# A change to a kernel

A Trainium2 kernel in raw Bass. Each change is traced through the code before it is run; then its result is given, and at the end why.

## The inputs

From the reference program:

~~~python
kernel_name = 'mk_perceiver_d2_seqx_r4_59ca26'
~~~

The reference program's inputs, by name, type and shape:

~~~text
x: float32 [4, 256, 256]
ctx_1024: float32 [4, 4096, 256]
mask_BxSxS2_ik1: int32 [4, 256, 4096]
L0_xattn_Wq: float32 [1024, 256]
L0_xattn_bq: float32 [1024]
L0_xattn_Wk: float32 [1024, 256]
L0_xattn_bk: float32 [1024]
L0_xattn_Wv: float32 [1024, 256]
L0_xattn_bv: float32 [1024]
L0_xattn_Wo: float32 [256, 1024]
L0_xattn_bo: float32 [256]
L0_attn_in_w: float32 [1024, 256]
L0_attn_conv_w: float32 [512, 1, 4]
L0_attn_conv_b: float32 [512]
L0_attn_xproj_w: float32 [48, 512]
L0_attn_dt_w: float32 [512, 16]
L0_attn_dt_b: float32 [512]
L0_attn_A_log: float32 [512, 16]
L0_attn_D: float32 [512]
L0_attn_out_w: float32 [256, 512]
L0_ffn_norm_gamma: float32 [256]
L0_ffn_slot_norm_gamma: float32 [256]
L0_ffn_slot_embeds: float32 [8, 128, 256]
L0_ffn_w1: float32 [8, 256, 1024]
L0_ffn_b1: float32 [8, 1024]
L0_ffn_w2: float32 [8, 1024, 256]
L0_ffn_b2: float32 [8, 256]
L1_xattn_Wq: float32 [256, 256]
L1_xattn_bq: float32 [256]
L1_xattn_Wk: float32 [256, 256]
L1_xattn_bk: float32 [256]
L1_xattn_Wv: float32 [256, 256]
L1_xattn_bv: float32 [256]
L1_xattn_Wo: float32 [256, 256]
L1_xattn_bo: float32 [256]
L1_attn_Wq: float32 [256, 256]
L1_attn_bq: float32 [256]
L1_attn_Wk: float32 [256, 256]
L1_attn_bk: float32 [256]
L1_attn_Wv: float32 [256, 256]
L1_attn_bv: float32 [256]
L1_attn_Wo: float32 [256, 256]
L1_attn_bo: float32 [256]
L1_ffn_w_gate: float32 [768, 256]
L1_ffn_w_up: float32 [768, 256]
L1_ffn_w_down: float32 [256, 768]
~~~

## The kernel

This version passes the check below. Parts that the changes do not touch are left out, as marked.

~~~python
from contextlib import ExitStack
import concourse.bass as bass
from concourse import mybir
F32 = mybir.dt.float32
F32R = mybir.dt.float32r
BF16 = mybir.dt.bfloat16
I32 = mybir.dt.int32
ALU = mybir.AluOpType
ACT = mybir.ActivationFunctionType
AX = mybir.AxisListType
RED = bass.bass_isa.ReduceOp
P = 128
BANK = 512
B = 4
S = 256
D = 256
S2 = 4096
KD = D // P
QT = S // P
NT = B * QT
TOK = B * S
LN_EPS = 1e-5
XN_DH = 16
XN_HEADS = 4
XN_GROUPS = D // XN_DH // XN_HEADS
class Stage:
    def __init__(self, k, name):
        self.sem = k.ctx.enter_context(k.nc.semaphore(name))
        self.count = 0
    def by(self, instruction, step=1):
        instruction.then_inc(self.sem, step)
        self.count += step
        return (self, self.count)
class Kernel:
    def __init__(self, nc, ctx, dram, out):
        self.nc, self.ctx, self.dram, self.out = nc, ctx, dram, out
        self.seen = {}
        self.pe, self.act, self.dve, self.pool, self.sp = nc.tensor, nc.scalar, nc.vector, nc.gpsimd, nc.sync
        self.stages = {}
    def sb(self, name, shape, dt=F32, *, scope=None):
        return (scope or self.ctx).enter_context(self.nc.sbuf_tensor(name, shape, dt))
    def stage(self, name):
        if name not in self.stages:
            self.stages[name] = Stage(self, name)
        return self.stages[name]
    def load(self, name, dst, src, queue=None, after=()):
        queue = queue or self.sp
        self.wait(queue, *after)
        return self.stage(name).by(queue.dma_start(dst, src), 16)
    def wait(self, engine, *marks):
        for mark in marks:
            if mark is None:
                continue
            stage, value = mark
            if self.seen.get((id(engine), stage), 0) < value:
                engine.wait_ge(stage.sem, value)
                self.seen[(id(engine), stage)] = value
def setup(k):
    k.X = k.sb("x_residual", [P, NT, D])
    k.PS = k.ctx.enter_context(k.nc.psum_tensor("psum", [P, 8, BANK], F32))
    k.bank_free = [None] * 8
    k.ident = k.sb("identity", [P, P])
# ... lines 63 to 70 left out
    cleared = consts.by(k.pool.memset(k.eps[:], LN_EPS))
    k.wait(k.pool, cleared)
    k.consts_ready = consts.by(k.pool.affine_select(
        out=k.ident[:], in_=k.ident[:], compare_op=ALU.not_equal, fill=1.0, base=0, pattern=[[-1, P]],
# ... lines 75 to 108 left out
def layer_norm(k, banks):
    ln = k.stage("ln_dve")
    for t in range(NT):
        k.wait(k.dve, k.x_ready[t])
        stats = ln.by(k.dve.bn_stats(k.stats[:, t, :], k.X[:, t, :]))
    k.wait(k.dve, stats)
    for t in range(NT):
        var = ln.by(k.dve.bn_aggr(k.mv[:, t, :], k.stats[:, t, :]))
    k.wait(k.act, var)
    root = k.stage("ln_act").by(k.act.activation(k.std[:], k.mv[:, :, 1], ACT.Sqrt, bias=k.eps[:, 0:1]))
    k.wait(k.dve, root)
    rstd = ln.by(k.dve.reciprocal(k.rstd[:], k.std[:]))
    k.wait(k.dve, rstd, var)
    k.y_ready = [ln.by(k.dve.tensor_scalar(k.Y[:, t, :], k.X[:, t, :], k.mv[:, t, 0:1], k.rstd[:, t:t + 1],
                                           ALU.subtract, ALU.mult)) for t in range(NT)]
    k.yt_ready = transposed(k, "yt", k.Y, k.y_ready, k.YT, banks)
def cross_attention_wide(k):
    DH, MASKED = 1024, -2.0 ** 15
    HK, CH = DH // P, S2 // BANK
    JC = BANK // P
    PIECES = 4
    scale = DH ** -0.5
    d = k.dram
    with ExitStack() as scope:
        def sb(name, shape, dt=F32):
            return k.sb("xw_" + name, shape, dt, scope=scope)
# ... lines 135 to 139 left out
        E = sb("scores", [P, 2, S2])
        wq, wk, wv, wo = (E[:, n // 2, n % 2 * HK * D:(n % 2 + 1) * HK * D].rearrange("p (k d) -> p k d", k=HK)
                          for n in range(4))
        ET = sb("weights_transposed", [P, 2, JC, P])
        A, M = sb("a", [P, KD, D]), sb("m", [P, KD, D])
        cq, u = sb("cq", [P, KD]), sb("u", [P, KD])
        small = sb("small", [P, 2, NT])
# ... lines 147 to 154 left out
        for name, tile in (("L0_xattn_Wq", wq), ("L0_xattn_Wk", wk)):
            w_in.append(k.load("xw_" + name, tile, d[name].rearrange("(k p) d -> p k d", p=P)))
        for name, tile in (("L0_xattn_bq", bq), ("L0_xattn_bk", bk), ("L0_xattn_bv", bv)):
            w_in.append(k.load("xw_" + name, tile[:], d[name], k.act))
        bo_in = k.load("xw_bo", bo[:], d["L0_xattn_bo"].rearrange("(a d) -> a d", a=1).partition_broadcast(P), k.act)
        ct_in, cn_in, mask_in = {}, {}, {}
        def load_ctxT(b, c, after=()):
            ct_in[b, c] = k.load(f"xw_ctxT{c}", ctxT[:, c, :, :],
                                 d["ctxT"][b].rearrange("(k p) s -> p k s", p=P)[:, :, c * BANK:(c + 1) * BANK],
                                 after=after)
        def load_ctxN(b, c, after=()):
            cn_in[b, c] = k.load(f"xw_ctxN{c}", ctxN[:, c, :, :],
                                 d["ctx_1024"][b, c * BANK:(c + 1) * BANK, :].rearrange("(j p) d -> p j d", p=P),
                                 after=after)
        def load_mask(i, after=()):
            mask_in[i] = k.load(f"xw_mask{i % 2}", mask[:, i % 2, :],
                                d["mask_BxSxS2_ik1"][i // QT, (i % QT) * P:(i % QT + 1) * P, :], after=after)
# ... lines 172 to 185 left out
        def folded(bank, left, right, out, after):
            k.wait(k.pe, k.bank_free[bank], *after)
            for c in range(KD):
                for h in range(HK):
                    last = k.pe.matmul(k.PS[:, bank, c * D:(c + 1) * D], left[:, h, c * P:(c + 1) * P], right[:, h, :],
                                       start=(h == 0), stop=(h == HK - 1))
            there = pe.by(last)
            k.wait(k.dve, there)
            k.bank_free[bank] = prep.by(k.dve.tensor_copy(out[:], k.PS[:, bank, :].rearrange("p (c n) -> p c n", c=KD)))
            return k.bank_free[bank]
# ... lines 196 to 208 left out
        n = 0
        for half in range(TOK // BANK):
            for c in range(KD):
                bank = 6 + n % 2
# ... lines 213 to 226 left out
        k.wait(k.dve, pe.by(last), vec_done)
        c_done = k.bank_free[5] = prep.by(k.dve.tensor_scalar(small[:, 0, :], k.PS[:, 5, 0:NT], beta[:, 0:1], -scale,
                                                              ALU.add, ALU.mult))
        k.wait(k.dve, c_done)
        fill_done = prep.by(k.dve.tensor_scalar(fill[:], small[:, 0, :], MASKED, None, ALU.add))
        M_done = folded(4, wv, wo, M, (wv_in, wo_in))
        k.wait(k.pe, k.bank_free[5], wide)
        for h in range(HK):
            last = k.pe.matmul(k.PS[:, 5, 0:D], bvB[:, h, :], wo[:, h, :], start=(h == 0), stop=(h == HK - 1))
        k.wait(k.dve, pe.by(last), bo_in)
        row = k.bank_free[5] = prep.by(k.dve.tensor_tensor(rowC[:], k.PS[:, 5, 0:D], bo[:], ALU.add))
        k.wait(k.pool, row, k.y_ready[NT - 1])
        plus = k.stage("xw_plus_pool")
        x_plus = [plus.by(k.pool.tensor_tensor(k.X[:, t, :], k.X[:, t, :], rowC[:], ALU.add)) for t in range(NT)]
        s_pe, s_dve, s_act = k.stage("xw_scores_pe"), k.stage("xw_scores_dve"), k.stage("xw_fill_act")
        t_pe, e_act = k.stage("xw_transposed_pe"), k.stage("xw_exp_act")
        t_act, t_dve = k.stage("xw_et_act"), k.stage("xw_et_dve")
        z_pe, z_act, z_dve = k.stage("xw_z_pe"), k.stage("xw_z_act"), k.stage("xw_z_dve")
        E_free, exp_done, scores_read = [A_done, row], {}, {}
        peaks_done, peak_done, exp_piece = {}, {}, {}
        S_BANKS, T_BANKS, Z_BANK, ZT_BANK, O_BANK = (0, 1, 2), (3, 4), 5, 6, 7
        ET_free = [None, None]
        count = {"s": 0, "t": 0}
        def scores(i):
            b = i // QT
            k.wait(k.act, E_free[i % 2], fill_done)
            filled = s_act.by(k.act.activation(E[:, i % 2, :], k.zero[:, 0:1].to_broadcast([P, S2]), ACT.Identity,
                                               bias=fill[:, i:i + 1]))
            for c in range(CH):
# ... lines 256 to 261 left out
                there = s_pe.by(last)
                if i % QT == QT - 1 and b + 1 < B:
                    load_ctxT(b + 1, c, after=(there,))
                k.wait(k.dve, there, filled, mask_in[i])
# ... lines 266 to 272 left out
        def exponentials(i, piece):
            if piece == 0:
                k.wait(k.dve, peaks_done[i])
                peak_done[i] = s_dve.by(k.dve.tensor_reduce(neg[:, i:i + 1], peaks[:, i % 2, :], AX.X, ALU.max,
                                                            negate=True))
            k.wait(k.act, peak_done[i], scores_read.get(i - 2))
            part = E[:, i % 2, piece * S2 // PIECES:(piece + 1) * S2 // PIECES]
            exp_done[i] = exp_piece[i, piece] = e_act.by(k.act.activation(
                part, part, ACT.Exp, bias=neg[:, i:i + 1], accum_out=sums[:, i % 2, piece:piece + 1]))
        def reciprocal_sum(i):
            k.wait(k.dve, exp_done[i])
            k.wait(k.dve, s_dve.by(k.dve.tensor_reduce(total[:, i:i + 1], sums[:, i % 2, :], AX.X, ALU.add)))
            scores_read[i] = s_dve.by(k.dve.reciprocal(rinv[:, i:i + 1], total[:, i:i + 1]))
        def weighted(i):
            b = i // QT
            et_ready = {}
            def turn(c):
                bank, slot = T_BANKS[c % 2], c % 2
                k.wait(k.pe, k.bank_free[bank], exp_piece[i, c * PIECES // CH])
                for j in range(JC):
                    at = c * BANK + j * P
                    last = k.pe.transpose(k.PS[:, bank, j * P:(j + 1) * P], E[:, i % 2, at:at + P], k.ident[:])
                there = t_pe.by(last)
                if c == CH - 1:
# ... lines 297 to 303 left out
            for c in range(CH):
# ... lines 305 to 307 left out
                for j in range(JC):
                    last = k.pe.matmul(k.PS[:, Z_BANK, 0:D], ET[:, c % 2, j, :], ctxN[:, c, j, :],
                                       start=(c + j == 0), stop=(c == CH - 1 and j == JC - 1))
                there = ET_free[c % 2] = z_pe.by(last)
                if i % QT == QT - 1 and b + 1 < B:
                    load_ctxN(b + 1, c, after=(there,))
                if i + 1 < NT and c >= CH - 2 - PIECES and c < CH - 2:
                    exponentials(i + 1, c - (CH - 2 - PIECES))
                if c == 1:
# ... lines 317 to 320 left out
            for c in range(KD):
                last = k.pe.transpose(k.PS[:, ZT_BANK, c * P:(c + 1) * P], z[:, c * P:(c + 1) * P], k.ident[:])
            z_free[0] = z_pe.by(last)
            k.wait(k.dve, z_free[0], zt_free[0])
# ... lines 325 to 331 left out
            k.x_ready[i] = k.bank_free[O_BANK] = z_dve.by(
                k.dve.tensor_tensor(k.X[:, i, :], k.X[:, i, :], k.PS[:, O_BANK, 0:D], ALU.add))
        z_free, zt_free = [None], [None]
        for i in range(NT):
# ... lines 336 to 343 left out
def mixer(k):
    DI, N, RANK, TAPS = 512, 16, 16, 4
    DT, PAD = DI // P, TAPS - 1
    HALF = 2 * S
    NQ = 2
    NU = N // NQ
    DECAYS, STATES = 3, 5
    AHEAD, BEHIND = 2, 2
    d = k.dram
    with ExitStack() as scope:
        def sb(name, shape, dt=F32):
            return k.sb("mx_" + name, shape, dt, scope=scope)
        out_w = sb("out_w", [P, DT, D])
        conv_w, conv_b = sb("conv_w", [P, DT, TAPS]), sb("conv_b", [P, DT])
        dt_w, dt_b = sb("dt_w", [P, DI]), sb("dt_b", [P, DT])
        A, skip = sb("a", [P, DT, N]), sb("skip", [P, DT])
        Bb, Cb = sb("b_all_channels", [P, N, HALF]), sb("c_all_channels", [P, N, HALF])
        in_w = Bb[:].rearrange("p n t -> p (n t)")[:, 0:2 * KD * DI].rearrange("p (k n) -> p k n", k=KD)
        xproj = Bb[:, N - 1, :].rearrange("p (k n) -> p k n", k=DT)
        xpad = Cb[:].rearrange("p n t -> p (n t)")[:, 0:2 * B * (PAD + S)].rearrange("p (a b s) -> p a b s", a=2, b=B)
        U = sb("u", [P, DT, TOK])
        gate = [k.Y[:].rearrange("p t d -> p (t d)")[:, i * TOK:(i + 1) * TOK] for i in range(2)]
        gate += [k.YT[:, 0, :], k.YT[:, 1, :]]
        delta = sb("delta", [P, DT, TOK])
        du = sb("du", [P, 2, HALF])
        xdbl = sb("dt_b_c", [P, TOK])
        decay, state = sb("decay", [P, DECAYS, NQ, HALF]), sb("state", [P, STATES, NQ, HALF])
        clear = k.stage("mx_clear")
        clear.by(k.pool.memset(xproj, 0.0))
        clear.by(k.pool.memset(dt_w[:], 0.0))
        cleared = clear.by(k.pool.memset(xpad[:, :, :, 0:PAD], 0.0))
        in_ready = k.load("mx_in_w", in_w, d["L0_attn_in_wT"].rearrange("(k p) n -> p k n", p=P))
        small = []
        for name, tile in (("conv_w", conv_w), ("conv_b", conv_b), ("dt_b", dt_b), ("D", skip), ("A_log", A)):
            small.append(k.load("mx_" + name, tile[:], d["L0_attn_" + name], k.act))
        small.append(k.load("mx_xproj", xproj[:, :, 0:RANK + 2 * N], d["L0_attn_xproj_wT"].rearrange(
            "(k p) n -> p k n", p=P), after=(cleared,)))
        small.append(k.load("mx_dt_w", dt_w[0:RANK, :], d["L0_attn_dt_wT"]))
        out_ready = k.load("mx_out_w", out_w[:], d["L0_attn_out_wT"].rearrange("(k p) n -> p k n", p=P))
        layer_norm(k, [0, 1, 2, 3])
        pe, act, dve, pool = (k.stage("mx_" + n) for n in ("pe", "act", "dve", "pool"))
        turn = [0]
        def bank():
            turn[0] += 1
            return (0, 1, 4, 5)[turn[0] % 4]
        context = context_projection(k, sb, (2, 3, 6, 7))
        def fill_in(pieces):
            for _ in range(pieces):
                next(context, None)
        xpad_free = [None, None]
        u_ready, gate_ready = [], []
        yt = [m for half in k.yt_ready for m in half]
        for m in range(2 * DT):
            slot = m % 2
            copied, held = [], []
            for half in range(2):
                b = bank()
                held.append(b)
                k.wait(k.pe, in_ready, k.bank_free[b], *yt)
                for kd in range(KD):
# ... lines 404 to 406 left out
                if m < DT:
                    k.wait(k.act, there, cleared, xpad_free[slot])
                    k.bank_free[b] = act.by(k.act.copy(xpad[:, slot, 2 * half:2 * half + 2, PAD:],
                                                       k.PS[:, b, :].rearrange("p (b s) -> p b s", b=2)))
                    copied.append(k.bank_free[b])
            if m == 2 * DT - 2:
                late = held
# ... lines 414 to 419 left out
            for mm, half, b in gates:
                k.wait(k.act, there)
                k.bank_free[b] = act.by(k.act.activation(gate[mm - DT][:, half * BANK:(half + 1) * BANK],
                                                         k.PS[:, b, :], ACT.Silu))
                gate_ready.append(k.bank_free[b])
            if m < DT:
                u = U[:, m, :].rearrange("p (b s) -> p b s", b=B)
                k.wait(k.dve, *copied, *small)
                tap = dve.by(k.dve.tensor_scalar(u, xpad[:, slot, :, 0:S], conv_w[:, m, 0:1], conv_b[:, m:m + 1],
                                                 ALU.mult, ALU.add))
                for j in range(1, TAPS):
                    k.wait(k.dve, tap)
                    tap = dve.by(k.dve.scalar_tensor_tensor(u, xpad[:, slot, :, j:j + S], conv_w[:, m, j:j + 1], u,
                                                            ALU.mult, ALU.add))
                xpad_free[slot] = tap
                k.wait(k.act, tap)
                u_ready.append(act.by(k.act.activation(U[:, m, :], U[:, m, :], ACT.Silu)))
                fill_in(2)
        fill_in(4)
        for half in range(2):
            b = bank()
            k.wait(k.pe, k.bank_free[b], *u_ready, *small)
            for m in range(DT):
                last = k.pe.matmul(k.PS[:, b, :], xproj[:, m, :], U[:, m, half * BANK:(half + 1) * BANK],
                                   start=(m == 0), stop=(m == DT - 1))
            k.wait(k.dve, pe.by(last))
            xdbl_ready = k.bank_free[b] = dve.by(k.dve.tensor_copy(xdbl[:, half * BANK:(half + 1) * BANK],
                                                                   k.PS[:, b, :]))
        k.wait(k.act, *small)
        k.wait(k.dve, act.by(k.act.activation(A[:], A[:], ACT.Exp)))
        A_ready = dve.by(k.dve.tensor_scalar(A[:], A[:], -1.0, None, ALU.mult))
        delta_ready = []
        for m in range(DT):
            lo = 4 * (m % 2)
            fill_in(2)
            e, w, lw = (Cb[:, N - 2 * (3 * (m % 2) + i + 1):N - 2 * (3 * (m % 2) + i), :].rearrange("p a t -> p (a t)")
                        for i in range(3))
            x = k.PS[:, lo:lo + 2, :].rearrange("p a t -> p (a t)")
            k.wait(k.pe, k.bank_free[lo], k.bank_free[lo + 1], xdbl_ready)
            for half in range(2):
                last = k.pe.matmul(k.PS[:, lo + half, :], dt_w[:, m * P:(m + 1) * P],
                                   xdbl[:, half * BANK:(half + 1) * BANK], start=True, stop=True)
            there = pe.by(last)
            k.wait(k.act, there, *delta_ready[m - 2:m - 1])
            size = act.by(k.act.activation(e, x, ACT.Abs, bias=dt_b[:, m:m + 1]))
            k.wait(k.act, size)
            e_done = act.by(k.act.activation(e, e, ACT.Exp, scale=-1.0))
            k.wait(k.dve, there, size)
            relu = dve.by(k.dve.tensor_scalar(delta[:, m, :], x, dt_b[:, m:m + 1], 0.0, ALU.add, ALU.max))
            k.bank_free[lo] = k.bank_free[lo + 1] = relu
            k.wait(k.dve, e_done)
            w_done = dve.by(k.dve.tensor_scalar(w, e, 1.0, None, ALU.add))
            k.wait(k.act, w_done)
            ln_done = act.by(k.act.activation(lw, w, ACT.Ln))
            k.wait(k.dve, ln_done, w_done)
            rest = dve.by(k.dve.scalar_tensor_tensor(w, w, 1.0, e, ALU.subtract, ALU.subtract))
            k.wait(k.dve, rest, relu)
            full = dve.by(k.dve.tensor_tensor(lw, lw, w, ALU.subtract))
            k.wait(k.dve, full)
            delta_ready.append(dve.by(k.dve.tensor_tensor(delta[:, m, :], delta[:, m, :], lw, ALU.add)))
        spread_pe, spread_act = k.stage("mx_spread_pe"), k.stage("mx_spread_act")
        decay_act, decay_pool = k.stage("mx_decay_act"), k.stage("mx_decay_pool")
        in_pool, scan_dve, out_dve = k.stage("mx_in_pool"), k.stage("mx_scan_dve"), k.stage("mx_out_dve")
        sum_pe, gated = k.stage("mx_sum_pe"), k.stage("mx_gated_dve")
        spread_ready, in_used, out_used = {}, {}, {}
        def spread(half, q):
            for n in range(q * NQ, (q + 1) * NQ):
                for row, dst, used in ((RANK + n, Bb, in_used.get(q)), (RANK + N + n, Cb, out_used.get(q))):
                    b = turn[0] % 2
                    turn[0] += 1
                    k.wait(k.pe, k.bank_free[b], xdbl_ready)
                    there = spread_pe.by(k.pe.matmul(k.PS[:, b, :], k.ident[:, row:row + 1].to_broadcast([P, P]),
                                                     xdbl[:, half * HALF:(half + 1) * HALF], start=True, stop=True))
                    k.wait(k.act, there, used, *delta_ready)
                    spread_ready[half, q] = k.bank_free[b] = spread_act.by(k.act.copy(dst[:, n, :], k.PS[:, b, :]))
        units = [(half, m, q) for half in range(2) for m in range(DT) for q in range(NU)]
        decay_free, state_free, du_ready, decay_ready = [None] * DECAYS, [None] * STATES, {}, {}
        in_done, C_ready, G_ready = {}, {}, {}
        def prepare(i):
            half, m, q = units[i]
            tokens = slice(half * HALF, (half + 1) * HALF)
            if q == 0:
                k.wait(k.pool, delta_ready[m], *u_ready, in_done.get(i - NU - 1))
                du_ready[half, m] = in_pool.by(k.pool.tensor_tensor(du[:, m % 2, :], delta[:, m, tokens],
                                                                    U[:, m, tokens], ALU.mult))
            k.wait(k.act, A_ready, delta_ready[m], delta_ready[-1], decay_free[i % DECAYS])
            for j in range(NQ):
                exped = decay_act.by(k.act.activation(decay[:, i % DECAYS, j, :], delta[:, m, tokens], ACT.Exp,
                                                      scale=A[:, m, q * NQ + j:q * NQ + j + 1]))
            k.wait(k.pool, exped)
            starts = decay[:, i % DECAYS, :, :].rearrange("p n (b s) -> p n b s", b=2)[:, :, :, 0]
            decay_ready[i] = decay_pool.by(k.pool.memset(starts, 0.0))
            k.wait(k.pool, du_ready[half, m], spread_ready[half, q], state_free[i % STATES])
            in_done[i] = in_used[q] = in_pool.by(k.pool.tensor_tensor(
                state[:, i % STATES, :, :], du[:, m % 2, None, :].to_broadcast([P, NQ, HALF]),
                Bb[:, q * NQ:(q + 1) * NQ, :], ALU.mult))
        def recur(i):
            half, m, q = units[i]
            h = state[:, i % STATES, :, :]
            flat = h.rearrange("p n t -> p (n t)")
            k.wait(k.dve, in_done[i], decay_ready[i])
            scanned = scan_dve.by(k.dve.tensor_tensor_scan(flat, decay[:, i % DECAYS, :, :].rearrange("p n t -> p (n t)"),
                                                           flat, 0.0, ALU.mult, ALU.add))
            decay_free[i % DECAYS] = scanned
            k.wait(k.dve, scanned, spread_ready[half, q])
            out = out_used[q] = out_dve.by(k.dve.tensor_tensor(h, h, Cb[:, q * NQ:(q + 1) * NQ, :], ALU.mult))
            C_ready[i] = out
        def total(i):
            half, m, q = units[i]
            out = C_ready[i]
            acc = 4 + (i // NU) % 2
            k.wait(k.pe, out, k.bank_free[acc])
            for j in range(NQ):
                last = k.pe.matmul(k.PS[:, acc, :], k.ident[:], state[:, i % STATES, j, :], start=(q + j == 0),
                                   stop=(q == NU - 1 and j == NQ - 1))
            summed = state_free[i % STATES] = sum_pe.by(last)
            if q == NU - 1:
                tokens = slice(half * HALF, (half + 1) * HALF)
                k.wait(k.dve, summed, du_ready[half, m], *gate_ready)
                y = gated.by(k.dve.scalar_tensor_tensor(U[:, m, tokens], U[:, m, tokens], skip[:, m:m + 1],
                                                        k.PS[:, acc, :], ALU.mult, ALU.add))
                k.bank_free[acc] = y
                k.wait(k.dve, y)
                G_ready[half, m] = gated.by(k.dve.tensor_tensor(U[:, m, tokens], U[:, m, tokens], gate[m][:, tokens],
                                                                ALU.mult))
        for q in range(NU):
            spread(0, q)
        for i in range(-AHEAD, len(units) + BEHIND):
            new = i + AHEAD
            if 0 <= new < len(units):
                if units[new][0] == 1 and units[new][1] == 0:
                    spread(1, units[new][2])
                prepare(new)
            if 0 <= i < len(units):
                fill_in(1)
                recur(i)
                fill_in(1)
            if 0 <= i - BEHIND:
                total(i - BEHIND)
        fill_in(len(units) * 4)
        done = k.stage("mx_out_pe")
        for t in range(NT):
            b = 6 + t % 2
            k.wait(k.pe, out_ready, k.bank_free[b], *(G_ready[t * P // HALF, m] for m in range(DT)))
            for m in range(DT):
                last = k.pe.matmul(k.PS[:, b, 0:D], U[:, m, t * P:(t + 1) * P], out_w[:, m, :], start=(m == 0),
                                   stop=(m == DT - 1))
            k.wait(k.dve, done.by(last))
            k.x_ready[t] = k.bank_free[b] = k.stage("mx_x_dve").by(
                k.dve.tensor_tensor(k.X[:, t, :], k.X[:, t, :], k.PS[:, b, 0:D], ALU.add))
    k.nc.all_engine_barrier()
def soft_moe(k):
    E, HID = 8, 1024
    HM = HID // P
    SLOTS = E * P
    NORM_MIN = 1e-12
    scale = float(D) ** 0.5
    d = k.dram
    with ExitStack() as scope:
        def sb(name, shape, dt=F32):
            return k.sb("moe_" + name, shape, dt, scope=scope)
# ... lines 581 to 585 left out
        b1, b2 = sb("b1", [P, E, HM]), sb("b2", [P, E, D])
        mix, mixT = sb("mix", [P, 2, SLOTS]), sb("mix_transposed", [P, E, TOK])
        mix_neg, mix_sum, mix_r = sb("mix_neg_max", [P, NT]), sb("mix_sum", [P, NT]), sb("mix_rsum", [P, NT])
        fill = sb("fill", [P, 2, TOK])
        fill_neg, fill_sum, fill_r = (sb(n, [P, E, B]) for n in ("fill_neg_max", "fill_sum", "fill_rsum"))
        fillT = sb("fill_transposed", [P, NT, P])
        slot_in = sb("slot_inputs", [P, 2, KD, B * P])
        H = sb("hidden", [P, HM, B * P])
        EO = sb("expert_out", [P, E, B, D])
# ... lines 595 to 601 left out
        def load_expert(e, h_done=None, eo_done=None):
            w1_in[e] = k.load(f"moe_w1_{e % 2}", w1[:, e % 2, :, :],
                              d["L0_ffn_w1"][e].rearrange("(k p) h -> p k h", p=P), after=(h_done,))
            w2_in[e] = k.load(f"moe_w2_{e % 2}", w2[:, e % 2, :, :],
                              d["L0_ffn_w2"][e].rearrange("(k p) n -> p k n", p=P), after=(eo_done,))
# ... lines 607 to 631 left out
        TURN, GO = (4, 5), (6, 7)
        turns, gos, hs = [0], [0], [0]
        def logits(stationary, moving, tile):
            k.wait(k.pe, k.bank_free[0], k.bank_free[1], *ready)
            for half in range(2):
                for kd in range(KD):
                    last = k.pe.matmul(k.PS[:, half, :], stationary[:, kd, tile * P:(tile + 1) * P],
                                       moving[:, kd, half * BANK:(half + 1) * BANK], start=(kd == 0), stop=(kd == KD - 1))
            return pe.by(last), k.PS[:, 0:2, :].rearrange("p a n -> p (a n)")
        def turned(sources, dst, after, dst_free, engine):
# ... lines 642 to 644 left out
            for j, src in enumerate(sources):
                last = k.pe.transpose(k.PS[:, bank, j * P:(j + 1) * P], src, k.ident[:])
            there = pe.by(last)
            k.wait(engine, there, *dst_free)
# ... lines 649 to 656 left out
        def mix_weights(t):
            there, L = logits(k.YT, slotsT, t)
            k.wait(k.dve, there)
            peak = dve.by(k.dve.tensor_reduce(mix_neg[:, t:t + 1], L, AX.X, ALU.max, negate=True))
            k.wait(k.act, peak, mix_free[t % 2])
            exped = act.by(k.act.activation(mix[:, t % 2, :], L, ACT.Exp, bias=mix_neg[:, t:t + 1],
                                            accum_out=mix_sum[:, t:t + 1]))
            k.bank_free[0] = k.bank_free[1] = mixed[t] = exped
            k.wait(k.dve, exped)
            mix_r_ready[t] = dve.by(k.dve.reciprocal(mix_r[:, t:t + 1], mix_sum[:, t:t + 1]))
        mix_r_ready = {}
        def mix_turned(t):
            for g in range(E // 4):
                there, mark = turned([mix[:, t % 2, e * P:(e + 1) * P] for e in range(4 * g, 4 * g + 4)],
                                     mixT[:, 4 * g:4 * g + 4, t * P:(t + 1) * P], (mixed[t],), (), k.dve)
                mixT_ready.append(mark)
            mix_free[t % 2] = there
        fill_free, filled, slot_ready = [None, None], {}, {}
        fillT_free, slot_in_free = [None], [None, None]
        fillT_ready = {}
        def fill_weights(e):
            there, L = logits(slotsT, k.YT, e)
            k.wait(k.dve, there)
            peak = dve.by(k.dve.tensor_reduce(fill_neg[:, e, :], L.rearrange("p (b s) -> p b s", b=B), AX.X, ALU.max,
                                              negate=True))
            k.wait(k.act, peak, fill_free[e % 2])
            for b in range(B):
# ... lines 684 to 691 left out
        def fill_turned(e):
            marks = []
            for g in range(NT // 4):
                there, mark = turned([fill[:, e % 2, t * P:(t + 1) * P] for t in range(4 * g, 4 * g + 4)],
                                     fillT[:, 4 * g:4 * g + 4, :], (filled[e],), (fillT_free[0],), k.dve)
                marks.append(mark)
            fill_free[e % 2] = there
            fillT_ready[e] = marks
# ... lines 700 to 729 left out
        def outputs(e, batches):
            for b in batches:
# ... lines 732 to 740 left out
                EO_ready[e, b] = k.bank_free[bank] = dve.by(k.dve.tensor_tensor(EO[:, e, b, :], k.PS[:, bank, 0:D],
                                                                                b2[:, e, :], ALU.add))
            H_free[0] = there
            return there
# ... lines 745 to 772 left out
def context_scratch(k):
    dram = k.nc.dram_tensor
    k.K_parts = dram("k_parts", (B, 3, D, S2), BF16, kind="Internal").ap()
    k.V_all = dram("v_all", (B, XN_GROUPS, P, S2 // P, XN_HEADS * XN_DH), F32, kind="Internal").ap()
    k.context_stored = {}
def split_words(k, hi_mark_stage, lo_mark_stage, x, hi, lo, hi_engine, lo_engine, after, free=()):
    k.wait(hi_engine, *after, *free)
    hi_done = hi_mark_stage.by(hi_engine.copy(hi, x) if hi_engine is k.act else hi_engine.tensor_copy(hi, x))
    k.wait(lo_engine, hi_done, *after, *free)
    return hi_done, lo_mark_stage.by(lo_engine.tensor_tensor(lo, x, hi.bitcast(F32), ALU.subtract))
def products(k, out, left, right, **group):
    terms = [(l[i], r[j]) for l, r in zip(left, right) for i, j in ((0, 0), (0, 1), (1, 0))]
    for n, (l, r) in enumerate(terms):
        last = k.pe.matmul(out, l, r, start=(n == 0), stop=(n == len(terms) - 1), **group)
    return last
def context_projection(k, sb, banks):
    CH, JC = S2 // BANK, BANK // P
# ... lines 790 to 796 left out
    V = sb("ctx_v", [P, XN_GROUPS, JC, XN_HEADS * XN_DH])
# ... lines 798 to 808 left out
    def fetch(i):
        if i >= len(chunks):
            return
        b, c = chunks[i]
        chunk_in[i] = k.load("ctx_chunk", ctxT[:], d["ctxT"][b].rearrange("(k p) s -> p k s", p=P)
                             [:, :, c * BANK:(c + 1) * BANK], after=chunk_free[0])
    def divide(i):
        split[i] = split_words(k, act, pool, ctxT[:], ctx2[:, i % 2, 0, :, :], ctx2[:, i % 2, 1, :, :], k.act, k.pool,
                               (chunk_in[i],), (words_free[i % 2],))
        chunk_free[0] = split[i]
    pending = []
    def advance():
        for steps in list(pending):
            steps.pop(0)()
            if not steps:
                pending.remove(steps)
    def k_piece(i, m, bank):
# ... lines 826 to 828 left out
        there = pe.by(products(k, x, [[wk2[:, a, kd, m * P:(m + 1) * P] for a in range(2)] for kd in range(KD)],
                               [[ctx2[:, i % 2, a, kd, :] for a in range(2)] for kd in range(KD)]))
        def rounded(n, there):
            k.wait(k.act, there, parts_free[slot] if n == 0 else None)
            return act.by(k.act.activation(parts[:, slot, n, :], x, ACT.Identity, bias=bk[:, m:m + 1]))
        state = [rounded(0, there)]
        def next_part(n):
            k.wait(k.pe, state[0])
            left = pe.by(k.pe.matmul(x, minus[:], parts[:, slot, n - 1, :], start=False, stop=True,
                                     skip_group_check=True))
            state[0] = rounded(n, left)
            if n == 2:
                k.bank_free[bank] = state[0]
                parts_free[slot] = k.context_stored["k", b, m, c] = k.load(
                    f"ctx_k_store{slot}", k.K_parts[b, :, m * P:(m + 1) * P, c * BANK:(c + 1) * BANK].rearrange(
                        "a p s -> p a s"), parts[:, slot, :, :], after=(state[0],))
# ... lines 845 to 853 left out
        there = words_free[i % 2] = pe.by(last)
# ... lines 855 to 880 left out
def cross_attention_narrow(k):
    G, HG, DH = XN_GROUPS, XN_HEADS, XN_DH
    W = 32
    KT = S2 // P
    STEPS = KT // 2
    PART_ROWS = 6 * DH
    ROWS = PART_ROWS + 3
    Q_PART, K_PART = (0, 1, 2, 0, 1, 0), (0, 0, 0, 1, 1, 2)
    HALVES = 2
    CH = S2 // BANK
    scale = DH ** -0.5
    d = k.dram
    Qd = k.nc.dram_tensor("q_parts", (3, D, TOK), BF16, kind="Internal").ap()
# ... lines 894 to 898 left out
    with ExitStack() as scope:
        def sb(name, shape, dt=F32):
            return k.sb("xn_" + name, shape, dt, scope=scope)
# ... lines 902 to 904 left out
        Q, K = sb("q_stack", [P, G * HG, TOK], BF16), sb("k_stack", [P, 2, HG, S2], BF16)
# ... lines 906 to 913 left out
        O, OT = sb("o", [P, QT, D]), sb("o_transposed", [P, KD, S])
# ... lines 915 to 928 left out
        def load_keys(n, half, after=()):
            b, g = groups[n]
            cols = slice(half * S2 // HALVES, (half + 1) * S2 // HALVES)
            stored = [k.context_stored["k", b, g * HG * DH // P, c] for c in range(CH)]
            for t in range(6):
                src = k.K_parts[b, K_PART[t], g * HG * DH:(g + 1) * HG * DH, cols].rearrange("(h i) s -> i h s", h=HG)
                K_in[n, half] = k.load(f"xn_keys{n % 2}{half}", K[t * DH:(t + 1) * DH, n % 2, :, cols], src,
                                       after=(*after, *stored))
        def load_values(n):
            b, g = groups[n]
            stored = [k.context_stored["v", b, c] for c in range(CH)]
            V_in[n] = k.load("xn_values", Vin[:], k.V_all[b, g], after=(Vin_free[0], *stored))
            k.wait(k.pool, V_in[n], V_free[n % 2], consts)
            V_ready[n] = Vin_free[0] = k.stage("xn_v_pool").by(k.pool.tensor_copy(
                V[:, n % 2, :, :, 0:DH], Vin[:].rearrange("p t (h n) -> p t h n", h=HG)))
        for half in range(HALVES):
# ... lines 945 to 952 left out
        for half in range(TOK // BANK):
# ... lines 954 to 976 left out
        MAX_BANKS, EXP_BANKS, ACC, MISC = (0, 1, 2), (3, 4, 5), 6, 7
        max_pe, max_dve = k.stage("xn_max_pe"), k.stage("xn_max_dve")
        exp_pe, exp_act = k.stage("xn_exp_pe"), k.stage("xn_exp_act")
        sum_pe, shift = k.stage("xn_sum_pe"), k.stage("xn_shift")
        out_pe, out_act, out_dve = k.stage("xn_out_pe"), k.stage("xn_out_act"), k.stage("xn_out_dve")
        turn = {"max": 0, "exp": 0}
        peaks_done, shift_ready, weights_ready, weights_free = {}, {}, {}, [None] * (2 * HG)
        def maxima(n, j, q, c):
            b, g = groups[n]
            bank = MAX_BANKS[turn["max"] % 3]
            turn["max"] += 1
            k.wait(k.pe, k.bank_free[bank], Q_in, K_in[n, c * HALVES // CH])
            there = max_pe.by(k.pe.matmul(
                k.PS[:, bank, :], Q[0:PART_ROWS, g * HG + j, b * S + q * P:b * S + (q + 1) * P],
                K[0:PART_ROWS, n % 2, j, c * BANK:(c + 1) * BANK], start=True, stop=True))
            k.wait(k.dve, there)
            peaks_done[n] = k.bank_free[bank] = max_dve.by(k.dve.tensor_reduce(
                peaks[:, n % 2, j, q, c:c + 1], k.PS[:, bank, :], AX.X, ALU.max))
# ... lines 995 to 1049 left out
        O_free, OT_free, sums_free = [None], [None], [None]
        def normalised(n, summed):
            b, g = groups[n]
            V_free[n % 2] = summed
            k.wait(k.act, summed, sums_free[0])
            copied = k.bank_free[ACC] = out_act.by(k.act.copy(sums[:], k.PS[:, ACC, 0:S]))
            k.wait(k.pe, copied, k.bank_free[MISC])
# ... lines 1057 to 1060 left out
            turned = k.PS[:, MISC, 0:QT * P].rearrange("p (q h w) -> p q h w", q=QT, h=HG)
            k.wait(k.dve, out_dve.by(k.dve.reciprocal(rsum[:], turned[:, :, :, DH])))
            for q in range(QT):
                mark = k.bank_free[MISC] = out_dve.by(k.dve.tensor_tensor(
# ... lines 1065 to 1095 left out
        for half in range(HALVES):
# ... lines 1097 to 1101 left out
        N = len(groups)
# ... lines 1103 to 1124 left out
def causal_attention(k):
    d = k.dram
    scale = D ** -0.5
    HIDDEN = -3.0e38
    with ExitStack() as scope:
        def sb(name, shape, dt=F32):
            return k.sb("ca_" + name, shape, dt, scope=scope)
# ... lines 1132 to 1135 left out
        A, AT = sb("weights", [P, NT, S]), sb("weights_transposed", [P, NT, S])
        neg, total, rsum = sb("neg_max", [P, NT]), sb("sum", [P, NT]), sb("rsum", [P, NT])
        O, OT = sb("o", [P, NT, D]), sb("o_transposed", [P, KD, TOK])
# ... lines 1139 to 1151 left out
        def bank():
            turn[0] += 1
            return turn[0] % 8
        k.wait(k.dve, *w_in)
        bq_scaled = dve.by(k.dve.tensor_scalar(bq[:], bq[:], scale, None, ALU.mult))
        for half in range(TOK // BANK):
# ... lines 1158 to 1224 left out
def quantised_mlp(k):
    I, BLOCK = 768, 32
    IT = I // P
    ROUND = 1.5 * 2.0 ** 23
    W_MAX, A_MAX, U_STEPS, SCALE_MIN = 7.0, 32767.0, 65536.0, 1e-12
    d = k.dram
    with ExitStack() as scope:
        def sb(name, shape, dt=F32):
            return k.sb("ml_" + name, shape, dt, scope=scope)
        w_up, w_gate, w_down = sb("w_up", [P, IT, D]), sb("w_gate", [P, IT, D]), sb("w_down", [P, KD, I])
        upT, gateT, downT = sb("up_t", [P, KD, I]), sb("gate_t", [P, KD, I]), sb("down_t", [P, IT, D])
        NB = IT * D // BLOCK
# ... lines 1237 to 1249 left out
        for n, (w, _) in enumerate(ws):
# ... lines 1251 to 1253 left out
            k.wait(k.dve, w_in[n])
            k.wait(k.dve, wd.by(k.dve.tensor_reduce(s, blocks, AX.X, ALU.max, apply_absolute_value=True)))
            k.wait(k.dve, wd.by(k.dve.tensor_scalar(s, s, 1.0 / W_MAX, SCALE_MIN, ALU.mult, ALU.max)))
            k.wait(k.pool, wd.by(k.dve.reciprocal(r, s)), w_in[n])
            spread = (P, NB, BLOCK)
            k.wait(k.pool, wp.by(k.pool.tensor_tensor(blocks, blocks, r[:, :, None].to_broadcast(spread), ALU.mult)))
            k.wait(k.pool, wp.by(k.pool.tensor_scalar(flat, flat, ROUND, None, ALU.add)))
            k.wait(k.pool, wp.by(k.pool.tensor_scalar(flat, flat, ROUND, W_MAX, ALU.subtract, ALU.min)))
            k.wait(k.pool, wp.by(k.pool.tensor_scalar(flat, flat, -W_MAX - 1.0, None, ALU.max)))
            w_ready.append(wp.by(k.pool.tensor_tensor(blocks, blocks, s[:, :, None].to_broadcast(spread), ALU.mult)))
# ... lines 1264 to 1266 left out
        def bank():
            turn[0] += 1
            return turn[0] % 6
        def turned(w, n, rows, cols, dst):
            marks = []
            for c in range(cols):
                for r0 in range(0, rows, 3):
                    b, width = bank(), min(3, rows - r0)
                    k.wait(k.pe, k.bank_free[b], w_ready[n])
                    for j in range(width):
                        last = k.pe.transpose(k.PS[:, b, j * P:(j + 1) * P], w[:, r0 + j, c * P:(c + 1) * P], k.ident[:])
                    k.wait(k.act, pe.by(last))
                    k.bank_free[b] = act.by(k.act.copy(dst[:, c, r0 * P:(r0 + width) * P], k.PS[:, b, 0:width * P]))
                    marks.append(k.bank_free[b])
            return marks[-1]
# ... lines 1282 to 1301 left out
        def quantise(v, n, ready):
            k.wait(k.act, ready, round_ready)
            mark = act.by(k.act.activation(v, v, ACT.Identity, bias=round_col[:, 0:1], scale=scales[:, n, 1:2]))
            k.wait(k.dve, mark)
            mark = dve.by(k.dve.tensor_scalar(v, v, ROUND, A_MAX, ALU.subtract, ALU.min))
            k.wait(k.dve, mark)
            return dve.by(k.dve.tensor_scalar(v, v, -A_MAX - 1.0, scales[:, n, 0:1], ALU.max, ALU.mult))
# ... lines 1309 to 1370 left out
def store(k):
    done = k.load("x_stored", k.out.rearrange("b (q p) d -> p (b q) d", p=P), k.X[:], after=k.x_ready)
    k.wait(k.sp, done)
LAYERS = [cross_attention_wide, mixer, soft_moe, cross_attention_narrow, causal_attention,
          quantised_mlp]
def program(nc, dram, out, upto=6):
    with ExitStack() as ctx:
        k = Kernel(nc, ctx, dram, out)
        setup(k)
        context_scratch(k)
        for layer in LAYERS[:upto]:
            layer(k)
        store(k)
# ... lines 1384 to 1402 left out
def kernel(**inputs):
    import concourse.bacc as bacc
    from concourse.bass_utils import run_bass_kernel_spmd
    arrays = host_layout(inputs)
    nc = bacc.Bacc("TRN2", target_bir_lowering=False, num_devices=1)
    dram = {name: nc.dram_tensor("in_" + name, a.shape, mybir.dt.from_np(a.dtype), kind="ExternalInput").ap()
            for name, a in arrays.items()}
    out = nc.dram_tensor("out_x", (B, S, D), F32, kind="ExternalOutput").ap()
    program(nc, dram, out)
    result = run_bass_kernel_spmd(nc, [{"in_" + name: a for name, a in arrays.items()}], core_ids=[0])
    return result.results[0]["out_x"]
~~~

## The check

Each version is built for the chip and then run in the instruction-level simulator with its race detector on. The run must end, and the outputs must be finite and agree with the reference within bounds. A version can fail by a data race, a semaphore race, a deadlock, NaN or inf, wrong values, a read of memory that it has not written, or a refusal by the build. The simulator fills memory that was never written with NaN and refuses most reads of bytes that still belong to an earlier tile.

## Change 1, to the kernel above

~~~diff
--- before.py
+++ after.py
@@ -360,14 +360,17 @@
         Bb, Cb = sb("b_all_channels", [P, N, HALF]), sb("c_all_channels", [P, N, HALF])
         in_w = Bb[:].rearrange("p n t -> p (n t)")[:, 0:2 * KD * DI].rearrange("p (k n) -> p k n", k=KD)
         xproj = Bb[:, N - 1, :].rearrange("p (k n) -> p k n", k=DT)
+        COPY = P // 2
         xpad = Cb[:].rearrange("p n t -> p (n t)")[:, 0:2 * B * (PAD + S)].rearrange("p (a b s) -> p a b s", a=2, b=B)
         U = sb("u", [P, DT, TOK])
         gate = [k.Y[:].rearrange("p t d -> p (t d)")[:, i * TOK:(i + 1) * TOK] for i in range(2)]
         gate += [k.YT[:, 0, :], k.YT[:, 1, :]]
         delta = sb("delta", [P, DT, TOK])
         du = sb("du", [P, 2, HALF])
-        xdbl = sb("dt_b_c", [P, TOK])
+        xwords = sb("dt_b_c_words", [P, TOK], F32R)
+        pick = sb("selector", [P, COPY], F32R)
         decay, state = sb("decay", [P, DECAYS, NQ, HALF]), sb("state", [P, STATES, NQ, HALF])
+        xdbl = decay[:, 0, :, :].rearrange("p n t -> p (n t)")
         clear = k.stage("mx_clear")
         clear.by(k.pool.memset(xproj, 0.0))
         clear.by(k.pool.memset(dt_w[:], 0.0))
@@ -376,8 +379,9 @@
         small = []
         for name, tile in (("conv_w", conv_w), ("conv_b", conv_b), ("dt_b", dt_b), ("D", skip), ("A_log", A)):
             small.append(k.load("mx_" + name, tile[:], d["L0_attn_" + name], k.act))
-        small.append(k.load("mx_xproj", xproj[:, :, 0:RANK + 2 * N], d["L0_attn_xproj_wT"].rearrange(
-            "(k p) n -> p k n", p=P), after=(cleared,)))
+        for at in (0, COPY):
+            small.append(k.load("mx_xproj", xproj[:, :, at:at + RANK + 2 * N], d["L0_attn_xproj_wT"].rearrange(
+                "(k p) n -> p k n", p=P), after=(cleared,)))
         small.append(k.load("mx_dt_w", dt_w[0:RANK, :], d["L0_attn_dt_wT"]))
         out_ready = k.load("mx_out_w", out_w[:], d["L0_attn_out_wT"].rearrange("(k p) n -> p k n", p=P))
         layer_norm(k, [0, 1, 2, 3])
@@ -432,10 +436,10 @@
                     tap = dve.by(k.dve.scalar_tensor_tensor(u, xpad[:, slot, :, j:j + S], conv_w[:, m, j:j + 1], u,
                                                             ALU.mult, ALU.add))
                 xpad_free[slot] = tap
+                fill_in(2)
                 k.wait(k.act, tap)
                 u_ready.append(act.by(k.act.activation(U[:, m, :], U[:, m, :], ACT.Silu)))
-                fill_in(2)
-        fill_in(4)
+        fill_in(2)
         for half in range(2):
             b = bank()
             k.wait(k.pe, k.bank_free[b], *u_ready, *small)
@@ -443,15 +447,18 @@
                 last = k.pe.matmul(k.PS[:, b, :], xproj[:, m, :], U[:, m, half * BANK:(half + 1) * BANK],
                                    start=(m == 0), stop=(m == DT - 1))
             k.wait(k.dve, pe.by(last))
-            xdbl_ready = k.bank_free[b] = dve.by(k.dve.tensor_copy(xdbl[:, half * BANK:(half + 1) * BANK],
-                                                                   k.PS[:, b, :]))
+            cols = slice(half * BANK, (half + 1) * BANK)
+            xdbl_ready = dve.by(k.dve.tensor_copy(xdbl[:, cols], k.PS[:, b, :]))
+            k.wait(k.dve, dve.by(k.dve.tensor_copy(xwords[:, cols], k.PS[:, b, :])))
+            words_ready = k.bank_free[b] = dve.by(k.dve.tensor_tensor(
+                xwords[COPY:, cols], k.PS[COPY:, b, :], xwords[COPY:, cols].bitcast(F32), ALU.subtract))
+        pick_ready = dve.by(k.dve.tensor_tensor(pick[:], k.ident[:, 0:COPY], k.ident[:, COPY:], ALU.add))
         k.wait(k.act, *small)
         k.wait(k.dve, act.by(k.act.activation(A[:], A[:], ACT.Exp)))
         A_ready = dve.by(k.dve.tensor_scalar(A[:], A[:], -1.0, None, ALU.mult))
         delta_ready = []
         for m in range(DT):
             lo = 4 * (m % 2)
-            fill_in(2)
             e, w, lw = (Cb[:, N - 2 * (3 * (m % 2) + i + 1):N - 2 * (3 * (m % 2) + i), :].rearrange("p a t -> p (a t)")
                         for i in range(3))
             x = k.PS[:, lo:lo + 2, :].rearrange("p a t -> p (a t)")
@@ -469,6 +476,7 @@
             k.bank_free[lo] = k.bank_free[lo + 1] = relu
             k.wait(k.dve, e_done)
             w_done = dve.by(k.dve.tensor_scalar(w, e, 1.0, None, ALU.add))
+            fill_in(2)
             k.wait(k.act, w_done)
             ln_done = act.by(k.act.activation(lw, w, ACT.Ln))
             k.wait(k.dve, ln_done, w_done)
@@ -487,9 +495,9 @@
                 for row, dst, used in ((RANK + n, Bb, in_used.get(q)), (RANK + N + n, Cb, out_used.get(q))):
                     b = turn[0] % 2
                     turn[0] += 1
-                    k.wait(k.pe, k.bank_free[b], xdbl_ready)
-                    there = spread_pe.by(k.pe.matmul(k.PS[:, b, :], k.ident[:, row:row + 1].to_broadcast([P, P]),
-                                                     xdbl[:, half * HALF:(half + 1) * HALF], start=True, stop=True))
+                    k.wait(k.pe, k.bank_free[b], words_ready, pick_ready)
+                    there = spread_pe.by(k.pe.matmul(k.PS[:, b, :], pick[:, row:row + 1].to_broadcast([P, P]),
+                                                     xwords[:, half * HALF:(half + 1) * HALF], start=True, stop=True))
                     k.wait(k.act, there, used, *delta_ready)
                     spread_ready[half, q] = k.bank_free[b] = spread_act.by(k.act.copy(dst[:, n, :], k.PS[:, b, :]))
         units = [(half, m, q) for half in range(2) for m in range(DT) for q in range(NU)]
@@ -523,16 +531,15 @@
             decay_free[i % DECAYS] = scanned
             k.wait(k.dve, scanned, spread_ready[half, q])
             out = out_used[q] = out_dve.by(k.dve.tensor_tensor(h, h, Cb[:, q * NQ:(q + 1) * NQ, :], ALU.mult))
-            C_ready[i] = out
+            k.wait(k.dve, out)
+            C_ready[i] = out_dve.by(k.dve.tensor_tensor(h[:, 0, :], h[:, 0, :], h[:, 1, :], ALU.add))
         def total(i):
             half, m, q = units[i]
             out = C_ready[i]
             acc = 4 + (i // NU) % 2
             k.wait(k.pe, out, k.bank_free[acc])
-            for j in range(NQ):
-                last = k.pe.matmul(k.PS[:, acc, :], k.ident[:], state[:, i % STATES, j, :], start=(q + j == 0),
-                                   stop=(q == NU - 1 and j == NQ - 1))
-            summed = state_free[i % STATES] = sum_pe.by(last)
+            summed = state_free[i % STATES] = sum_pe.by(k.pe.matmul(
+                k.PS[:, acc, :], k.ident[:], state[:, i % STATES, 0, :], start=(q == 0), stop=(q == NU - 1)))
             if q == NU - 1:
                 tokens = slice(half * HALF, (half + 1) * HALF)
                 k.wait(k.dve, summed, du_ready[half, m], *gate_ready)
@@ -542,13 +549,11 @@
                 k.wait(k.dve, y)
                 G_ready[half, m] = gated.by(k.dve.tensor_tensor(U[:, m, tokens], U[:, m, tokens], gate[m][:, tokens],
                                                                 ALU.mult))
-        for q in range(NU):
-            spread(0, q)
         for i in range(-AHEAD, len(units) + BEHIND):
             new = i + AHEAD
             if 0 <= new < len(units):
-                if units[new][0] == 1 and units[new][1] == 0:
-                    spread(1, units[new][2])
+                if units[new][1] == 0:
+                    spread(units[new][0], units[new][2])
                 prepare(new)
             if 0 <= i < len(units):
                 fill_in(1)
~~~

### Trace

1. The diff, in order.
 - `xdbl` becomes a view of `decay` slot 0. `xwords` [P, 1024] and `pick` [P, 64], both F32R, are new.
 - The xproj load becomes two DMAs, columns 0..47 and 64..111, both through `k.load("mx_xproj", ...)`.
 - `fill_in` calls move: before the u Silu, from 4 to 2 after the loop, and after `w_done`.
 - The projection copy now writes `xdbl`, `xwords` and a difference on partitions 64..127; `pick` is built from `k.ident`.
 - `spread` multiplies `pick` by `xwords`.
 - `recur` adds state j=1 into j=0; `total` issues one matmul.
 - `spread(0, q)` moves into the unit loop.

2. Shapes of xproj. `xproj = Bb[:, N - 1, :]` has 512 words, seen as k=4, n=128. The second load ends at column 64+48 = 112, inside 128. Columns 48..63 and 112..127 keep the memset zero. `in_w` covers the first 2048 words of Bb, n = 0..3, so row 15 is separate. Both loads wait for `cleared`, which is the last of three Pool increments on one stage. Bounds close.

3. Semaphores of the two xproj loads. `load` does `self.wait(queue, *after)` and then `.by(queue.dma_start(dst, src), 16)`. Trip at=0 yields mark (mx_xproj, 16); trip at=64 yields (mx_xproj, 32). Both are appended to `small`. Between the two on SP there is only the `cleared` wait, already seen on the second trip, so it emits nothing. Both DMAs are in flight on one semaphore.

4. Does any engine wait for the 16? The first reader is `k.wait(k.dve, *copied, *small)` at m=0. For the mark of 16, `seen` is 0 < 16, so `wait_ge(sem, 16)` is issued; then the mark of 32 gives `wait_ge(sem, 32)`. The ACT wait at `k.wait(k.act, *small)` and the PE wait before the xproj matmuls do likewise. The DMA page of the Trainium skill says that each DMA climbs by engine completions, that two in flight on one semaphore can satisfy a lower threshold with mixed increments, and that the issuing queue does not order completions. So the value 16 can be met by either load's increments, or by parts of both.

5. Does anything order the first DMA before the second? The `after` list is `(cleared,)` for both, and no SP wait names mx_xproj. Nothing does. The data are nevertheless safe, because each reader also waits for 32 before it touches xproj. The intermediate wait itself remains ambiguous, which is the semaphore fault in the check's terms. By contrast, `load_keys` puts six loads on one stage but keeps only the last mark in `K_in[n, half]`, so its threshold is the full total.

6. The alias of xdbl. 2*512 = 1024 words equals TOK. DVE writes both halves; the dt matmuls read them after `xdbl_ready`. The first decay write is `prepare(0)`, after ACT waits for `delta_ready[-1]`, which follows all four rounds of dt matmuls. `spread` for half 1 now reads `xwords`, so no late read of xdbl is left. It closes.

7. Words and selector. For half 0, `tensor_copy(xwords[:, 0:512])` is waited for, then partitions 64..127 receive PSUM minus the bitcast rounded word. One input is PSUM and one is SBUF, starts are all partition 64, and the output is 4 bytes in SBUF. `k.bank_free[b]` is the last read. Rows 0..47 hold the high words, 64..111 the remainders. `pick[:, row]` is 1 at `row` and at `row+64`; the largest row is 16+16+15 = 47 < 64. The sum restores x nearly to fp32. Both ident inputs start at partition 0.

8. Is ident ready for DVE? Its Pool writer marks `consts_ready`. Earlier PE transposes use ident, and DVE work after PE results follows them; the exact wait lies in left-out `transposed` and `setup`. The printed lines show no fault. PE waits for both `words_ready` and `pick_ready`, and both matmul operands are F32R.

9. Space. `xwords` replaces 4096 bytes by 4096; `pick` adds 256 bytes per partition. The context buffers are left out, so the total cannot be formed; growth is small.

10. Spread order. The loop starts at i=-2, new=0: `spread(0,0)`, then `prepare(0)`. At new=7 it is `spread(0,7)`, which writes Bb row 15 over xproj. The ACT copy waits for a PE matmul issued after the xproj reads, and for all `delta_ready`, which also covers the Cb temporaries. At new=32 `spread(1,0)` waits for the uses by unit 24 of `in_used[0]` and `out_used[0]`; recur has reached 29, so both are recorded. At new=39, unit 31 is recorded too (recur has reached 36). Banks 0 and 1 carry `bank_free` marks. Closed.

11. State sum. For unit 0 `h` is multiplied, DVE waits for `out`, and the add writes `h[:, 0, :]`. PE waits for `C_ready`. The slot is freed by `sum_pe`, which follows the add and hence the read of `h[:, 1, :]`. At q=0 start is true and at q=7 stop is true; middle trips accumulate. The removed inner loop had no wait. `out_used[q]` still covers the Cb read.

12. Moved fills. Each printed wait names an instruction already emitted, so moving generator steps creates no visible cycle. `fill_in(len(units) * 4)` still drains the rest. The steps inside context_projection are partly left out.

13. Weighing. Values, aliases, banks and slots hold in the printed lines. The one defect is the threshold 16 on mx_xproj with two unordered DMAs adding to it; it is issued on every schedule and comes early in the mixer, at m=0. Since the later wait for 32 protects the data, some chance remains that it is accepted. The forecast is that the race detector reports a semaphore race.

Verdict before the run: it fails with a semaphore race (chance of passing: 28 in 100).

### Result

The version failed with a semaphore race.

~~~text
SemaphoreRace: DVE (I-2062) waits for semaphore $154 mx_xproj >= 16, which can be met by SP (I-1964) (incremented it to 16) and also by SP (I-1965) (incremented it to 32): on hardware the wait may pass after either.
~~~

## Trying a fix

Steps 3 to 5 found it. SP (I-1964) and SP (I-1965) are the loads for `at` 0 and 64, both counted on `mx_xproj` ($154). DVE (I-2062) waits for 16 because `small` keeps the first mark. The repair must leave only the total, 32, to wait for.

~~~diff
--- before.py
+++ after.py
@@ -381,6 +381,7 @@
             small.append(k.load("mx_" + name, tile[:], d["L0_attn_" + name], k.act))
         for at in (0, COPY):
-            small.append(k.load("mx_xproj", xproj[:, :, at:at + RANK + 2 * N], d["L0_attn_xproj_wT"].rearrange(
-                "(k p) n -> p k n", p=P), after=(cleared,)))
+            xproj_in = k.load("mx_xproj", xproj[:, :, at:at + RANK + 2 * N], d["L0_attn_xproj_wT"].rearrange(
+                "(k p) n -> p k n", p=P), after=(cleared,))
+        small.append(xproj_in)
         small.append(k.load("mx_dt_w", dt_w[0:RANK, :], d["L0_attn_dt_wT"]))
         out_ready = k.load("mx_out_w", out_w[:], d["L0_attn_out_wT"].rearrange("(k p) n -> p k n", p=P))
~~~

`small` now holds one xproj mark, 32, so DVE, ACT and PE never wait for 16, and 32 is reached only when both loads have landed. No semaphore or byte is added. What remains is a fault that the early stop hid: the moved fills around left-out steps, the `decay` alias under `xdbl`, or the accuracy of the split words. The printed waits cover these, so passing is likely. Chance of passing: 80 in 100.

The patched version passed the check.

The run confirms that removing the mark of 16 clears the race; nothing ran on a chip. The patch cures the fault and gives up nothing, as both loads still overlap. "The repair must leave only the total" is too strong: a semaphore per load, each waited to 16, also serves. "The printed waits cover these" is false: no wait covers the accuracy of the split words, nor the left-out steps.

## Why change 1 failed

A wait must not be meetable by different increments that nothing orders: that rule comes from the check's message, and the Trainium skill's DMA page gives the mechanism. Before the change a single load used this stage, so 16 was its full count.

On a chip the early pass at 16 would do no harm here: every engine that waits on `*small` goes on to wait for the full total before it uses `xproj`. This follows from the code and was not run.

The trace in hindsight. The forecast of a semaphore race was right. Steps 3 and 4 decided it, and step 5 rightly found that nothing orders the two loads and that the later wait protects the data. Step 4 wrongly calls the DVE wait at m=0 the first reader: DVE waits there but never reads `xproj`, and its readers are the later PE matmuls. Step 8 rested partly on the left-out `transposed` and `setup`, step 9 on unprinted context buffers, and step 12 on the partly printed `context_projection`. The patched version differs only in which mark is kept, so its pass settles these for the build and simulator: space, `ident` before `pick`, and the moved `fill_in` calls. It settles nothing about the chip. The trace named no second fault, and none showed.

To carry over. When one DMA becomes several on the same semaphore with no wait between them, check every mark that consumers receive: a wait on an intermediate total, by an engine not already ordered after increments that meet it, is ambiguous unless the further increments are ordered after that wait or after the increments it counts, even if a later wait for the full total protects the data.
